# A change to a kernel

A Trainium2 kernel in Tile for eight cores. Each change is traced through the code before it is run; then its result is given, and at the end why.

## The inputs

From the reference program:

~~~python
kernel_name = 'mk_conv_seq_d4_conv_nchw16_583793'
~~~

The reference program's inputs, by name, type and shape, before any split over the cores:

~~~text
x: bfloat16 [1, 16, 2048, 2048]
L0_conv_qw1: bfloat16 [1, 2048, 1, 2, 16]
L0_conv_qw2: bfloat16 [1, 2048, 1, 2, 16]
L0_conv_kw1: bfloat16 [1, 2048, 1, 2, 16]
L0_conv_kw2: bfloat16 [1, 2048, 1, 2, 16]
L0_conv_qdd: bfloat16 [1, 2048, 1, 16]
L0_conv_kdd: bfloat16 [1, 2048, 1, 16]
L0_conv_w: bfloat16 [1, 16, 16]
L1_conv_qw1: bfloat16 [1, 2048, 1, 2, 16]
L1_conv_qw2: bfloat16 [1, 2048, 1, 2, 16]
L1_conv_kw1: bfloat16 [1, 2048, 1, 2, 16]
L1_conv_kw2: bfloat16 [1, 2048, 1, 2, 16]
L1_conv_qdd: bfloat16 [1, 2048, 1, 16]
L1_conv_kdd: bfloat16 [1, 2048, 1, 16]
L1_conv_w: bfloat16 [1, 16, 16]
L2_conv_w: bfloat16 [1, 16, 16]
L2_conv_qw1: bfloat16 [1, 2048, 1, 2, 16]
L2_conv_qw2: bfloat16 [1, 2048, 1, 2, 16]
L2_conv_kw1: bfloat16 [1, 2048, 1, 2, 16]
L2_conv_kw2: bfloat16 [1, 2048, 1, 2, 16]
L2_conv_qdd: bfloat16 [1, 2048, 1, 16]
L2_conv_kdd: bfloat16 [1, 2048, 1, 16]
L3_conv_qw1: bfloat16 [1, 2048, 1, 2, 16]
L3_conv_qw2: bfloat16 [1, 2048, 1, 2, 16]
L3_conv_kw1: bfloat16 [1, 2048, 1, 2, 16]
L3_conv_kw2: bfloat16 [1, 2048, 1, 2, 16]
L3_conv_qdd: bfloat16 [1, 2048, 1, 16]
L3_conv_kdd: bfloat16 [1, 2048, 1, 16]
L3_conv_w: bfloat16 [1, 16, 16]
~~~

## The kernel

This version passes the check below.

~~~python
import numpy as np
from concourse import mybir
import concourse.bass as bass
from concourse.libnrt import PhysicalAddress
from concourse.replica_groups import get_dma_mask_from_physical, logical_to_physical_core_id
BF = mybir.dt.bfloat16
F32 = mybir.dt.float32
U32 = mybir.dt.uint32
ADD = mybir.AluOpType.add
MULT = mybir.AluOpType.mult
CORES = ("core_a", "core_b", "hbm")
CHUNKS = (32, 64, 64, 64, 32)
RB = 16
SB = 32
def input_shard_spec():
    spec = {"x": (None, None, None, CORES)}
    for l in range(4):
        for n in ("qw1", "qw2", "kw1", "kw2"):
            spec[f"L{l}_conv_{n}"] = (None, CORES, None, None, None)
        for n in ("qdd", "kdd"):
            spec[f"L{l}_conv_{n}"] = (None, CORES, None, None)
    return spec
def ap(t, offset, dims):
    a = t[tuple(slice(None) for _ in t.shape)] if not isinstance(t, bass.AP) else t
    return bass.AP(tensor=a.tensor, offset=a.offset + offset, ap=[list(d) for d in dims])
def kernel(tc, ins, outs):
    nc = tc.nc
    x, out = ins["x"], outs[0]
    T, S = out.shape[2], out.shape[3]
    TP, SL = T // 8, S // 8
    pid = nc.sync.partition_id()
    group = [list(range(8))]
    const = np.zeros((128, 32), np.float32)
    for p in range(128):
        const[p, p % 16] = 1.0
        const[p, 16 + (p // 16) % 2] = 1.0
    const_d = nc.inline_tensor(const, name="const_tab")
    with (
        tc.tile_pool(name="keep", bufs=1) as keep,
        tc.tile_pool(name="work", bufs=1) as work,
        tc.tile_pool(name="dram", bufs=1, space=bass.MemoryType.DRAM) as dram,
        tc.tile_pool(name="ps", bufs=4, space=bass.MemoryType.PSUM) as psum,
    ):
        diag = keep.tile([128, 16], BF, name="diag")
        nc.gpsimd.dma_start(out=diag[:], in_=const_d[:, 0:16])
        bexp = [keep.tile([128, SB, 128], BF, name=f"bexp{i}") for i in range(4)]
        aexp = [keep.tile([128, RB, 128], BF, name=f"aexp{i}") for i in range(4)]
        for t in bexp + aexp:
            nc.vector.memset(t[:].rearrange("p a b -> p (a b)").bitcast(U32), 0)
        c2b = [keep.tile([128, 2, SL, 16], BF, name=f"c2b{l}") for l in range(4)]
        c2a = [keep.tile([128, 2, 64, 16], BF, name=f"c2a{i}") for i in range(2)]
        for t in c2b + c2a:
            nc.vector.memset(t[:].rearrange("p a b c -> p (a b c)").bitcast(U32), 0)
        bd = [dram.tile([16, SL, 16], BF, name=f"bd{l}") for l in range(4)]
        am = [dram.tile([16, TP, 16], BF, name=f"am{l}") for l in range(4)]
        stage = [dram.tile([7, 128, nt * SL], BF, name=f"stage{i}") for i, nt in enumerate(CHUNKS)]
        ag = [dram.tile([8, 16, TP, 16], BF, name=f"ag{l}") for l in range(4)]
        with tc.tile_pool(name="prep", bufs=1) as prep:
            for l in range(4):
                for side in ("k", "q"):
                    w1 = ins[f"L{l}_conv_{side}w1"]
                    w2 = ins[f"L{l}_conv_{side}w2"]
                    dd = ins[f"L{l}_conv_{side}dd"]
                    R = w1.shape[1] // 8
                    w1t = prep.tile([128, R * 2], BF, name="w1t")
                    w2b = prep.tile([128, R, 2, 16], BF, name="w2b")
                    ddt = prep.tile([128, R], BF, name="ddt")
                    with nc.allow_non_contiguous_dma(reason="small transposed weight loads"):
                        for g in range(8):
                            ps = slice(16 * g, 16 * g + 16)
                            nc.sync.dma_start(out=w1t[ps], in_=ap(w1, g * R * 32, [[1, 16], [16, R * 2]]))
                            nc.sync.dma_start(out=ddt[ps], in_=ap(dd, g * R * 16, [[1, 16], [16, R]]))
                            nc.sync.dma_start(
                                out=w2b[ps].rearrange("p a b c -> p (a b c)"),
                                in_=ap(w2, g * R * 32, [[0, 16], [1, R * 32]]),
                            )
                    w1v = w1t[:].rearrange("p (r i) -> p r i", i=2)
                    u0 = prep.tile([128, R, 16], F32, name="u0")
                    u1 = prep.tile([128, R, 16], F32, name="u1")
                    shp = [128, R, 16]
                    nc.vector.tensor_tensor(out=u0[:], in0=w2b[:, :, 0, :], in1=w1v[:, :, 0:1].to_broadcast(shp), op=MULT)
                    nc.vector.tensor_tensor(out=u1[:], in0=w2b[:, :, 1, :], in1=w1v[:, :, 1:2].to_broadcast(shp), op=MULT)
                    nc.vector.tensor_tensor(out=u0[:], in0=u0[:], in1=u1[:], op=ADD)
                    db = diag[:].unsqueeze(1).to_broadcast(shp)
                    if side == "q":
                        wt = prep.tile([128, 16], BF, name="wt")
                        w = ins[f"L{l}_conv_w"]
                        for g in range(8):
                            nc.sync.dma_start(out=wt[16 * g:16 * g + 16], in_=w[0])
                        wd = prep.tile([128, 16], F32, name="wd")
                        nc.vector.tensor_tensor(out=wd[:], in0=wt[:], in1=diag[:], op=ADD)
                        nc.vector.tensor_tensor(out=u0[:], in0=u0[:], in1=wd[:].unsqueeze(1).to_broadcast(shp), op=ADD)
                    nc.vector.tensor_tensor(out=u1[:], in0=db, in1=ddt[:].unsqueeze(2).to_broadcast(shp), op=MULT)
                    cm = prep.tile([128, R, 16], BF, name="cm")
                    nc.vector.tensor_tensor(out=cm[:], in0=u0[:], in1=u1[:], op=ADD)
                    dst = bd[l] if side == "k" else am[l]
                    for g in range(8):
                        nc.sync.dma_start(out=dst[:, g * R:(g + 1) * R, :], in_=cm[16 * g:16 * g + 16])
                    if side == "k":
                        for h in range(8):
                            nc.sync.dma_start(out=c2b[l][16 * h:16 * h + 16, h % 2], in_=bd[l][:])
                    else:
                        with tc.collective(replica_groups=group, shared_outs=[ag[l][:]], sems=1) as cc:
                            inc = cc.remote_dma_broadcast_einops(
                                ag[l][:].rearrange("r m t n -> r m (t n)"),
                                am[l][:].rearrange("m t n -> m (t n)"),
                                remote_sem=cc.sems[0], repeat="R p f -> S p R f" if False else "R p f -> S R p f",
                            )
                            cc.wait_inc(cc.sems[0], inc, acquire=[ag[l][:]])
        buf = [work.tile([128, 64, SL], BF, name=f"buf{i}") for i in range(2)]
        ia = ib = ic = 0
        t0 = 0
        for ci, nt in enumerate(CHUNKS):
            for l in range(4):
                src, dst = buf[l % 2], buf[(l + 1) % 2]
                if l == 0:
                    for r in range(0, nt, RB):
                        for h in range(8):
                            nc.sync.dma_start(
                                out=src[16 * h:16 * h + 16, r:r + RB, :],
                                in_=ap(x, (h * TP + t0 + r) * SL, [[T * SL, 16], [SL, RB], [1, SL]]),
                            )
                ca = c2a[ic % 2]
                ic += 1
                for h in range(8):
                    nc.sync.dma_start(out=ca[16 * h:16 * h + 16, h % 2, 0:nt, :], in_=ag[l][h, :, t0:t0 + nt, :])
                def evac(first, o, p):
                    if first:
                        nc.scalar.copy(out=o, in_=p)
                    else:
                        nc.vector.tensor_tensor(out=o, in0=p, in1=o, op=ADD)
                def expand(e, c, n, r0):
                    for q in range(4):
                        ps = slice(32 * q, 32 * q + 32)
                        nc.gpsimd.tensor_copy(
                            out=e[ps, 0:n, 32 * q:32 * q + 32].rearrange("p r (e n) -> p r e n", e=2).bitcast(U32),
                            in_=c[ps, :, r0:r0 + n, :].rearrange("p e r n -> p r e n").bitcast(U32),
                        )
                def rows(first):
                    nonlocal ia
                    for r in range(0, nt, RB):
                        e = aexp[ia % 4]
                        ia += 1
                        expand(e, ca, RB, r)
                        for b in range(0, RB, 4):
                            pt = psum.tile([128, 4, SL], F32, name="pt")
                            for j in range(4):
                                nc.tensor.matmul(pt[:, j, :], lhsT=e[:, b + j, :], rhs=src[:, r + b + j, :], start=True, stop=True)
                            evac(first, dst[:, r + b:r + b + 4, :], pt[:])
                def cols(first):
                    nonlocal ib
                    npt = 1024 // nt
                    for s0 in range(0, SL, SB):
                        e = bexp[ib % 4]
                        ib += 1
                        expand(e, c2b[l], SB, s0)
                        step = min(npt, SB)
                        for b in range(0, SB, step):
                            pt = psum.tile([128, 1024], F32, name="pt")
                            pv = pt[:, 0:step * nt].rearrange("p (s t) -> p s t", t=nt)
                            for j in range(step):
                                nc.tensor.matmul(pv[:, j, :], lhsT=e[:, b + j, :], rhs=src[:, 0:nt, s0 + b + j], start=True, stop=True)
                            evac(first, dst[:, 0:nt, s0 + b:s0 + b + step].rearrange("p t s -> p s t"), pv)
                if l % 2 == 0:
                    rows(True)
                    cols(False)
                else:
                    cols(True)
                    rows(False)
            fin = buf[0]
            with tc.collective(replica_groups=group, shared_outs=[stage[ci][:]], sems=1, alternate_barrier_sems=True) as cc:
                for arm in tc.SwitchCoreId([mybir.EngineType.Pool], n=128):
                    rank = arm.logical % 8
                    if rank == 0:
                        cc.wait_entry_barrier(synchronizes=[stage[ci][:]])
                        cc.wait_inc(cc.sems[0], 3 * 16 + 4 * 8, acquire=[stage[ci][:]])
                        continue
                    tgt = logical_to_physical_core_id(arm.logical - rank, arm.node_id_4)
                    mask = get_dma_mask_from_physical(int(arm) % 128, tgt % 128)
                    cc.remote_dma(
                        stage[ci][rank - 1],
                        fin[:, 0:nt, :].rearrange("p t s -> p (t s)"),
                        remote_sem=cc.sems[0], pid=tgt % 8, routing_id=arm.pa.rid, dma_engine_mask=mask,
                    )
            for r in range(1, 8):
                for h in range(8):
                    nc.sync.dma_start(
                        out=ap(out, (h * TP + t0) * S + r * SL, [[T * S, 16], [S, nt], [1, SL]]),
                        in_=stage[ci][r - 1, 16 * h:16 * h + 16, :].rearrange("p (t s) -> p t s", s=SL),
                        cond=(pid == 0), cond_hint=True,
                    )
            for r in range(0, nt, RB):
                for h in range(8):
                    nc.sync.dma_start(
                        out=ap(out, (h * TP + t0 + r) * S, [[T * S, 16], [S, RB], [1, SL]]),
                        in_=fin[16 * h:16 * h + 16, r:r + RB, :],
                        cond=(pid == 0), cond_hint=True,
                    )
            t0 += nt
~~~

## The check

Each version is built for the chip and then run in the instruction-level simulator with its race detector on. The run must end, and the outputs must be finite and agree with the reference within bounds. A version can fail by a data race, a semaphore race, a deadlock, NaN or inf, wrong values, a read of memory that it has not written, or a refusal by the build. The simulator fills memory that was never written with NaN and refuses most reads of bytes that still belong to an earlier tile. Tile gives a tile its slot at its first write; tiles of one tag take their slots in the order in which the code first writes them, while other ready work may be reordered; a deadlock over slots is found when the kernel is built.

## Change 1, to the kernel above

~~~diff
--- before.py
+++ after.py
@@ -10,8 +10,11 @@
 MULT = mybir.AluOpType.mult
 CORES = ("core_a", "core_b", "hbm")
 CHUNKS = (32, 64, 64, 64, 32)
+LOCAL = False
 RB = 16
-SB = 32
+SB = 16
+NB = 3
+HG = 4
 def input_shard_spec():
     spec = {"x": (None, None, None, CORES)}
     for l in range(4):
@@ -23,177 +26,265 @@
 def ap(t, offset, dims):
     a = t[tuple(slice(None) for _ in t.shape)] if not isinstance(t, bass.AP) else t
     return bass.AP(tensor=a.tensor, offset=a.offset + offset, ap=[list(d) for d in dims])
+def merge(a, b, lag):
+    res = list(a[:lag])
+    ia, ib = lag, 0
+    while ia < len(a) or ib < len(b):
+        if ib < len(b):
+            res.append(b[ib])
+            ib += 1
+        if ia < len(a):
+            res.append(a[ia])
+            ia += 1
+    return res
 def kernel(tc, ins, outs):
     nc = tc.nc
     x, out = ins["x"], outs[0]
     T, S = out.shape[2], out.shape[3]
     TP, SL = T // 8, S // 8
+    R = TP
     pid = nc.sync.partition_id()
     group = [list(range(8))]
-    const = np.zeros((128, 32), np.float32)
-    for p in range(128):
-        const[p, p % 16] = 1.0
-        const[p, 16 + (p // 16) % 2] = 1.0
-    const_d = nc.inline_tensor(const, name="const_tab")
     with (
         tc.tile_pool(name="keep", bufs=1) as keep,
-        tc.tile_pool(name="work", bufs=1) as work,
         tc.tile_pool(name="dram", bufs=1, space=bass.MemoryType.DRAM) as dram,
-        tc.tile_pool(name="ps", bufs=4, space=bass.MemoryType.PSUM) as psum,
+        tc.tile_pool(name="ps", bufs=2, space=bass.MemoryType.PSUM) as psum,
     ):
-        diag = keep.tile([128, 16], BF, name="diag")
-        nc.gpsimd.dma_start(out=diag[:], in_=const_d[:, 0:16])
         bexp = [keep.tile([128, SB, 128], BF, name=f"bexp{i}") for i in range(4)]
-        aexp = [keep.tile([128, RB, 128], BF, name=f"aexp{i}") for i in range(4)]
-        for t in bexp + aexp:
-            nc.vector.memset(t[:].rearrange("p a b -> p (a b)").bitcast(U32), 0)
+        aexp = [keep.tile([128, RB, 128], BF, name=f"aexp{i}") for i in range(2)]
         c2b = [keep.tile([128, 2, SL, 16], BF, name=f"c2b{l}") for l in range(4)]
         c2a = [keep.tile([128, 2, 64, 16], BF, name=f"c2a{i}") for i in range(2)]
-        for t in c2b + c2a:
-            nc.vector.memset(t[:].rearrange("p a b c -> p (a b c)").bitcast(U32), 0)
+        buf = [keep.tile([128, 64, SL], BF, name=f"buf{i}") for i in range(2)]
         bd = [dram.tile([16, SL, 16], BF, name=f"bd{l}") for l in range(4)]
         am = [dram.tile([16, TP, 16], BF, name=f"am{l}") for l in range(4)]
-        stage = [dram.tile([7, 128, nt * SL], BF, name=f"stage{i}") for i, nt in enumerate(CHUNKS)]
         ag = [dram.tile([8, 16, TP, 16], BF, name=f"ag{l}") for l in range(4)]
+        sp = [dram.tile([128, 8, SL], BF, name=f"sp{j}") for j in range(TP // 8)]
+        def load_x(X, r, t):
+            for h in range(8):
+                nc.sync.dma_start(
+                    out=X[16 * h:16 * h + 16, r:r + RB, :],
+                    in_=ap(x, (h * TP + t) * SL, [[T * SL, 16], [SL, RB], [1, SL]]),
+                )
         with tc.tile_pool(name="prep", bufs=1) as prep:
+            w1s = prep.tile([128, 8, 2, 2, 16], BF, name="w1s")
+            w2s = prep.tile([128, 8, 2, 2, 16], BF, name="w2s")
+            dds = prep.tile([128, 8, 2, 16], BF, name="dds")
+            wb = prep.tile([128, 4, 256], BF, name="wb")
+            wi = prep.tile([128, 4, 256], F32, name="wi")
+            def memz(eng, t):
+                n = len(t.shape)
+                v = t[:].rearrange("p a b -> p (a b)") if n == 3 else t[:].rearrange("p a b c -> p (a b c)")
+                eng.memset(v.bitcast(U32), 0)
             for l in range(4):
-                for side in ("k", "q"):
-                    w1 = ins[f"L{l}_conv_{side}w1"]
-                    w2 = ins[f"L{l}_conv_{side}w2"]
-                    dd = ins[f"L{l}_conv_{side}dd"]
-                    R = w1.shape[1] // 8
-                    w1t = prep.tile([128, R * 2], BF, name="w1t")
-                    w2b = prep.tile([128, R, 2, 16], BF, name="w2b")
-                    ddt = prep.tile([128, R], BF, name="ddt")
-                    with nc.allow_non_contiguous_dma(reason="small transposed weight loads"):
-                        for g in range(8):
-                            ps = slice(16 * g, 16 * g + 16)
-                            nc.sync.dma_start(out=w1t[ps], in_=ap(w1, g * R * 32, [[1, 16], [16, R * 2]]))
-                            nc.sync.dma_start(out=ddt[ps], in_=ap(dd, g * R * 16, [[1, 16], [16, R]]))
-                            nc.sync.dma_start(
-                                out=w2b[ps].rearrange("p a b c -> p (a b c)"),
-                                in_=ap(w2, g * R * 32, [[0, 16], [1, R * 32]]),
+                for k, side in enumerate("kq"):
+                    e = nc.sync if k == 0 else nc.scalar
+                    i = 2 * l + k
+                    for t, n in ((w1s, "w1"), (w2s, "w2"), (dds, "dd")):
+                        w = 64 if n != "dd" else 32
+                        o = t[:, i].rearrange("p a b c -> p (a b c)") if n != "dd" else t[:, i].rearrange("p a b -> p (a b)")
+                        e.dma_start(out=o, in_=ap(ins[f"L{l}_conv_{side}{n}"], 0, [[w, 128], [1, w]]))
+                nc.scalar.dma_start(out=wb[:, l, :], in_=ap(ins[f"L{l}_conv_w"], 0, [[0, 128], [1, 256]]))
+                if l == 0:
+                    for r in range(0, CHUNKS[0], RB):
+                        load_x(buf[0], r, r)
+            memz(nc.vector, c2b[0])
+            for t in bexp + c2a + aexp:
+                memz(nc.gpsimd, t)
+            def compact(l, k):
+                i = 2 * l + k
+                v = nc.vector
+                u0 = prep.tile([128, 2, 16, 16], F32, name="u0")
+                u1 = prep.tile([128, 2, 16, 16], F32, name="u1")
+                cm = prep.tile([128, 2, 256], BF, name="cm", bufs=2)
+                shp = [128, 2, 16, 16]
+                for j, u in enumerate((u0, u1)):
+                    v.tensor_tensor(
+                        out=u[:],
+                        in0=w2s[:, i, :, j, :].unsqueeze(2).to_broadcast(shp),
+                        in1=w1s[:, i, :, j, :].unsqueeze(3).to_broadcast(shp), op=MULT,
+                    )
+                f0 = u0[:].rearrange("p r m n -> p r (m n)")
+                f1 = u1[:].rearrange("p r m n -> p r (m n)")
+                if k:
+                    v.tensor_copy(out=wi[:, l, :], in_=wb[:, l, :])
+                    v.tensor_scalar_add(wi[:, l, 0:256:17], wi[:, l, 0:256:17], 1.0)
+                    v.tensor_tensor(out=f0, in0=f0, in1=wi[:, l, :].unsqueeze(1).to_broadcast([128, 2, 256]), op=ADD)
+                v.tensor_tensor(out=f1[:, :, 0:256:17], in0=f1[:, :, 0:256:17], in1=dds[:, i], op=ADD)
+                v.tensor_tensor(out=cm[:], in0=f0, in1=f1, op=ADD)
+                dst = am[l] if k else bd[l]
+                for r in range(2):
+                    nc.sync.dma_start(
+                        out=ap(dst, r * 16, [[32, 128], [R * 16, 16], [1, 16]]),
+                        in_=cm[:, r, :].rearrange("p (m n) -> p m n", n=16),
+                    )
+                if not k:
+                    for h in range(8):
+                        nc.scalar.dma_start(out=c2b[l][16 * h:16 * h + 16, h % 2], in_=bd[l][:])
+            compact(0, 1)
+            compact(0, 0)
+            for l in range(1, 4):
+                compact(l, 1)
+                memz(nc.vector if l != 2 else nc.gpsimd, c2b[l])
+                compact(l, 0)
+        def gather():
+            with tc.collective(replica_groups=group, shared_outs=[a[:] for a in ag], sems=4) as cg:
+                for l in range(4):
+                    inc = cg.remote_dma_broadcast_einops(
+                        ag[l][:].rearrange("r m t n -> r m (t n)"), am[l][:].rearrange("m t n -> m (t n)"),
+                        remote_sem=cg.sems[l], repeat="R p f -> S R p f",
+                    )
+                    cg.wait_inc(cg.sems[l], inc, acquire=[ag[l][:]])
+        if not LOCAL:
+            gather()
+        with tc.tile_pool(name="stage", bufs=1) as stp:
+            stg = [stp.tile([128, HG, 7, SL], BF, name=f"stg{i}") for i in range(NB)]
+            cm_ = cc = None
+            if not LOCAL:
+                cm_ = tc.collective(replica_groups=group, shared_outs=[st[:] for st in stg], sems=2 * NB)
+                cc = cm_.__enter__()
+            nround = 0
+            def one_round(j, hh):
+                nonlocal nround
+                k = nround
+                nround += 1
+                b = k % NB
+                st = stg[b]
+                if not LOCAL:
+                    for arm in tc.SwitchCoreId([mybir.EngineType.Pool], n=128):
+                        rank = arm.logical % 8
+                        if rank == 0:
+                            if k >= NB:
+                                cc.remote_sem_update_broadcast(cc.sems[NB + b], release=[st[:]])
+                                cc.wait_inc(cc.sems[NB + b], 2, acquire=[st[:]])
+                            else:
+                                cc.wait_entry_barrier(synchronizes=[st[:]])
+                            cc.wait_inc(cc.sems[b], HG * (3 * 16 + 4 * 8), acquire=[st[:]])
+                            continue
+                        tgt = logical_to_physical_core_id(arm.logical - rank, arm.node_id_4)
+                        mask = get_dma_mask_from_physical(int(arm) % 128, tgt % 128)
+                        if k >= NB:
+                            cc.wait_inc(cc.sems[NB + b], 2, block_collective=True)
+                        for i in range(HG):
+                            cc.remote_dma(
+                                st[:, i, rank - 1, :],
+                                sp[j][16 * (hh + i):16 * (hh + i) + 16].rearrange("m t s -> (m t) s"),
+                                remote_sem=cc.sems[b], pid=tgt % 8, routing_id=arm.pa.rid, dma_engine_mask=mask,
                             )
-                    w1v = w1t[:].rearrange("p (r i) -> p r i", i=2)
-                    u0 = prep.tile([128, R, 16], F32, name="u0")
-                    u1 = prep.tile([128, R, 16], F32, name="u1")
-                    shp = [128, R, 16]
-                    nc.vector.tensor_tensor(out=u0[:], in0=w2b[:, :, 0, :], in1=w1v[:, :, 0:1].to_broadcast(shp), op=MULT)
-                    nc.vector.tensor_tensor(out=u1[:], in0=w2b[:, :, 1, :], in1=w1v[:, :, 1:2].to_broadcast(shp), op=MULT)
-                    nc.vector.tensor_tensor(out=u0[:], in0=u0[:], in1=u1[:], op=ADD)
-                    db = diag[:].unsqueeze(1).to_broadcast(shp)
-                    if side == "q":
-                        wt = prep.tile([128, 16], BF, name="wt")
-                        w = ins[f"L{l}_conv_w"]
-                        for g in range(8):
-                            nc.sync.dma_start(out=wt[16 * g:16 * g + 16], in_=w[0])
-                        wd = prep.tile([128, 16], F32, name="wd")
-                        nc.vector.tensor_tensor(out=wd[:], in0=wt[:], in1=diag[:], op=ADD)
-                        nc.vector.tensor_tensor(out=u0[:], in0=u0[:], in1=wd[:].unsqueeze(1).to_broadcast(shp), op=ADD)
-                    nc.vector.tensor_tensor(out=u1[:], in0=db, in1=ddt[:].unsqueeze(2).to_broadcast(shp), op=MULT)
-                    cm = prep.tile([128, R, 16], BF, name="cm")
-                    nc.vector.tensor_tensor(out=cm[:], in0=u0[:], in1=u1[:], op=ADD)
-                    dst = bd[l] if side == "k" else am[l]
-                    for g in range(8):
-                        nc.sync.dma_start(out=dst[:, g * R:(g + 1) * R, :], in_=cm[16 * g:16 * g + 16])
-                    if side == "k":
-                        for h in range(8):
-                            nc.sync.dma_start(out=c2b[l][16 * h:16 * h + 16, h % 2], in_=bd[l][:])
+                for i in range(HG):
+                    nc.sync.dma_start(
+                        out=ap(out, ((hh + i) * TP + 8 * j) * S + SL, [[T * S, 16], [S, 8], [1, 7 * SL]]),
+                        in_=st[:, i].rearrange("p r s -> p (r s)"),
+                        cond=(pid == 0), cond_hint=True,
+                    )
+            pending = []
+            ia = ib = ic = 0
+            nexp = 0
+            def expand(e, c, n, r0):
+                nonlocal nexp
+                eng = "pdpapdpa"[nexp % 8]
+                nexp += 1
+                for q in range(4):
+                    ps = slice(32 * q, 32 * q + 32)
+                    o = e[ps, 0:n, 32 * q:32 * q + 32].rearrange("p r (e n) -> p r e n", e=2)
+                    i = c[ps, :, r0:r0 + n, :].rearrange("p e r n -> p r e n")
+                    if eng == "p":
+                        nc.gpsimd.tensor_copy(out=o.bitcast(U32), in_=i.bitcast(U32))
+                    elif eng == "d":
+                        nc.vector.tensor_copy(out=o, in_=i)
                     else:
-                        with tc.collective(replica_groups=group, shared_outs=[ag[l][:]], sems=1) as cc:
-                            inc = cc.remote_dma_broadcast_einops(
-                                ag[l][:].rearrange("r m t n -> r m (t n)"),
-                                am[l][:].rearrange("m t n -> m (t n)"),
-                                remote_sem=cc.sems[0], repeat="R p f -> S p R f" if False else "R p f -> S R p f",
-                            )
-                            cc.wait_inc(cc.sems[0], inc, acquire=[ag[l][:]])
-        buf = [work.tile([128, 64, SL], BF, name=f"buf{i}") for i in range(2)]
-        ia = ib = ic = 0
-        t0 = 0
-        for ci, nt in enumerate(CHUNKS):
-            for l in range(4):
-                src, dst = buf[l % 2], buf[(l + 1) % 2]
-                if l == 0:
-                    for r in range(0, nt, RB):
+                        nc.scalar.copy(out=o, in_=i)
+            def evac(first, o, p):
+                if first:
+                    nc.scalar.copy(out=o, in_=p)
+                else:
+                    nc.vector.tensor_tensor(out=o, in0=p, in1=o, op=ADD)
+            def get_psum(first):
+                return psum.tile([128, 1024], F32, name="pf" if first else "pg")
+            class Layer:
+                def __init__(self, ci, l):
+                    self.ci, self.l, self.nt, self.t0 = ci, l, CHUNKS[ci], sum(CHUNKS[:ci])
+                    X, Y = buf[ci % 2], buf[1 - ci % 2]
+                    self.src, self.dst = (X, Y) if l % 2 == 0 else (Y, X)
+                    self.ca = None
+                def load(self):
+                    nonlocal ic
+                    if self.ca is None:
+                        self.ca = c2a[ic % 2]
+                        ic += 1
                         for h in range(8):
                             nc.sync.dma_start(
-                                out=src[16 * h:16 * h + 16, r:r + RB, :],
-                                in_=ap(x, (h * TP + t0 + r) * SL, [[T * SL, 16], [SL, RB], [1, SL]]),
+                                out=self.ca[16 * h:16 * h + 16, h % 2, 0:self.nt, :],
+                                in_=ag[self.l][h, :, self.t0:self.t0 + self.nt, :],
                             )
-                ca = c2a[ic % 2]
-                ic += 1
-                for h in range(8):
-                    nc.sync.dma_start(out=ca[16 * h:16 * h + 16, h % 2, 0:nt, :], in_=ag[l][h, :, t0:t0 + nt, :])
-                def evac(first, o, p):
-                    if first:
-                        nc.scalar.copy(out=o, in_=p)
-                    else:
-                        nc.vector.tensor_tensor(out=o, in0=p, in1=o, op=ADD)
-                def expand(e, c, n, r0):
-                    for q in range(4):
-                        ps = slice(32 * q, 32 * q + 32)
-                        nc.gpsimd.tensor_copy(
-                            out=e[ps, 0:n, 32 * q:32 * q + 32].rearrange("p r (e n) -> p r e n", e=2).bitcast(U32),
-                            in_=c[ps, :, r0:r0 + n, :].rearrange("p e r n -> p r e n").bitcast(U32),
+                def row(self, r):
+                    nonlocal ia
+                    first = self.l % 2 == 0
+                    self.load()
+                    e = aexp[ia % 2]
+                    ia += 1
+                    expand(e, self.ca, RB, r)
+                    for b in range(0, RB, 4):
+                        pt = get_psum(first)
+                        pv = pt[:].rearrange("p (t s) -> p t s", s=SL)
+                        for j in range(4):
+                            nc.tensor.matmul(pv[:, j, :], lhsT=e[:, b + j, :], rhs=self.src[:, r + b + j, :], start=True, stop=True)
+                        evac(first, self.dst[:, r + b:r + b + 4, :], pv)
+                    if self.l == 3:
+                        self.finish(r)
+                def finish(self, r):
+                    t = self.t0 + r
+                    for j in range(t // 8, (t + RB) // 8):
+                        nc.sync.dma_start(out=sp[j][:], in_=self.dst[:, 8 * j - self.t0:8 * j - self.t0 + 8, :], cond=(pid != 0), cond_hint=True)
+                        pending.extend((j, hh) for hh in range(0, 8, HG))
+                    for h in range(8):
+                        nc.sync.dma_start(
+                            out=ap(out, (h * TP + t) * S, [[T * S, 16], [S, RB], [1, SL]]),
+                            in_=self.dst[16 * h:16 * h + 16, r:r + RB, :],
+                            cond=(pid == 0), cond_hint=True,
                         )
-                def rows(first):
-                    nonlocal ia
-                    for r in range(0, nt, RB):
-                        e = aexp[ia % 4]
-                        ia += 1
-                        expand(e, ca, RB, r)
-                        for b in range(0, RB, 4):
-                            pt = psum.tile([128, 4, SL], F32, name="pt")
-                            for j in range(4):
-                                nc.tensor.matmul(pt[:, j, :], lhsT=e[:, b + j, :], rhs=src[:, r + b + j, :], start=True, stop=True)
-                            evac(first, dst[:, r + b:r + b + 4, :], pt[:])
-                def cols(first):
+                    if self.ci + 1 < len(CHUNKS) and r < CHUNKS[self.ci + 1]:
+                        load_x(self.src, r, self.t0 + self.nt + r)
+                    if r + RB == self.nt and self.ci + 1 < len(CHUNKS):
+                        for rr in range(self.nt, CHUNKS[self.ci + 1], RB):
+                            load_x(self.src, rr, self.t0 + self.nt + rr)
+                def col(self, s0):
                     nonlocal ib
-                    npt = 1024 // nt
-                    for s0 in range(0, SL, SB):
-                        e = bexp[ib % 4]
-                        ib += 1
-                        expand(e, c2b[l], SB, s0)
-                        step = min(npt, SB)
-                        for b in range(0, SB, step):
-                            pt = psum.tile([128, 1024], F32, name="pt")
-                            pv = pt[:, 0:step * nt].rearrange("p (s t) -> p s t", t=nt)
-                            for j in range(step):
-                                nc.tensor.matmul(pv[:, j, :], lhsT=e[:, b + j, :], rhs=src[:, 0:nt, s0 + b + j], start=True, stop=True)
-                            evac(first, dst[:, 0:nt, s0 + b:s0 + b + step].rearrange("p t s -> p s t"), pv)
-                if l % 2 == 0:
-                    rows(True)
-                    cols(False)
-                else:
-                    cols(True)
-                    rows(False)
-            fin = buf[0]
-            with tc.collective(replica_groups=group, shared_outs=[stage[ci][:]], sems=1, alternate_barrier_sems=True) as cc:
-                for arm in tc.SwitchCoreId([mybir.EngineType.Pool], n=128):
-                    rank = arm.logical % 8
-                    if rank == 0:
-                        cc.wait_entry_barrier(synchronizes=[stage[ci][:]])
-                        cc.wait_inc(cc.sems[0], 3 * 16 + 4 * 8, acquire=[stage[ci][:]])
-                        continue
-                    tgt = logical_to_physical_core_id(arm.logical - rank, arm.node_id_4)
-                    mask = get_dma_mask_from_physical(int(arm) % 128, tgt % 128)
-                    cc.remote_dma(
-                        stage[ci][rank - 1],
-                        fin[:, 0:nt, :].rearrange("p t s -> p (t s)"),
-                        remote_sem=cc.sems[0], pid=tgt % 8, routing_id=arm.pa.rid, dma_engine_mask=mask,
-                    )
-            for r in range(1, 8):
-                for h in range(8):
-                    nc.sync.dma_start(
-                        out=ap(out, (h * TP + t0) * S + r * SL, [[T * S, 16], [S, nt], [1, SL]]),
-                        in_=stage[ci][r - 1, 16 * h:16 * h + 16, :].rearrange("p (t s) -> p t s", s=SL),
-                        cond=(pid == 0), cond_hint=True,
-                    )
-            for r in range(0, nt, RB):
-                for h in range(8):
-                    nc.sync.dma_start(
-                        out=ap(out, (h * TP + t0 + r) * S, [[T * S, 16], [S, RB], [1, SL]]),
-                        in_=fin[16 * h:16 * h + 16, r:r + RB, :],
-                        cond=(pid == 0), cond_hint=True,
-                    )
-            t0 += nt
+                    first = self.l % 2 == 1
+                    nt = self.nt
+                    e = bexp[ib % 4]
+                    ib += 1
+                    expand(e, c2b[self.l], SB, s0)
+                    pt = get_psum(first)
+                    pv = pt[:, 0:SB * nt].rearrange("p (s t) -> p s t", t=nt)
+                    for j in range(SB):
+                        nc.tensor.matmul(pv[:, j, :], lhsT=e[:, j, :], rhs=self.src[:, 0:nt, s0 + j], start=True, stop=True)
+                    evac(first, self.dst[:, 0:nt, s0:s0 + SB].rearrange("p t s -> p s t"), pv)
+                def rows(self):
+                    return [lambda r=r: self.row(r) for r in range(0, self.nt, RB)]
+                def cols(self):
+                    return [lambda s=s: self.col(s) for s in range(0, SL, SB)]
+            def run(units, total):
+                nonlocal credit
+                for u in units:
+                    u()
+                    credit += rate
+                    while credit >= 1 and pending:
+                        one_round(*pending.pop(0))
+                        credit -= 1
+                    credit = min(credit, 1.0)
+            credit = 0.0
+            rate = 0.0
+            carry = []
+            for ci, nt in enumerate(CHUNKS):
+                L = [Layer(ci, l) for l in range(4)]
+                run(merge(carry, L[0].rows(), min(2, len(carry))), 0)
+                rate = len(pending) / (2 * SL // SB * 2 + 2 * nt // RB)
+                run(merge(L[0].cols(), L[1].cols(), 2), 0)
+                run(merge(L[1].rows(), L[2].rows(), 1), 0)
+                run(merge(L[2].cols(), L[3].cols(), 2), 0)
+                carry = L[3].rows()
+            run(carry, 0)
+            while pending:
+                one_round(*pending.pop(0))
+            if cm_ is not None:
+                cm_.__exit__(None, None, None)
~~~

### Trace

1. Hunks in order.
 - Constants: `SB` 32 to 16, new `NB = 3`, `HG = 4`, `LOCAL = False`.
 - New `merge(a, b, lag)` interleaves two unit lists.
 - The const table and `diag` go. `aexp` shrinks to 2. `buf` moves to `keep`. DRAM `stage` is replaced by DRAM `sp` plus SBUF `stg`.
 - PSUM: one tag with 4 buffers becomes tags `pf` and `pg` with 2 each.
 - Weight prep is rewritten around `compact` with positions on partitions. Four gather collectives become one with 4 semaphores.
 - A second collective with `sems=2 * NB` stays open over the whole compute, with `one_round` inside.
 - `expand` is spread over Pool, DVE and ACT. Layers become row and column units run in merged order, and the buffer parity depends on `ci`.

2. Sizes. `CHUNKS` sums to 256, so TP = 256. The old `pt` shapes `[128, 4, SL]` and `[128, 1024]`, and the old writes of 8 groups into `bd[l]`, fit SL = 256. PSUM: 1024 fp32 = 4 KiB = 2 banks, times 2 tags times 2 buffers = 8 banks, exactly full. SBUF `keep`: bexp 4×4096, aexp 2×4096, c2b 4×16384, c2a 2×4096, buf 2×32768 = 163840 bytes. `stg` is 3×4×7×256×2 = 43008, total 206848. The Trainium skill's SBUF page gives about 208 KiB usable, so it fits by about 6,000 bytes. `prep` (about 14.5 KiB) is closed before `stage` opens.

3. Weight algebra. Each partition holds 2 positions: 64 elements of w1, 64 of w2, 32 of dd, and 128×2 = 256. `u[p,r,m,n] = w2[n]*w1[m]`, as the old code had with m on partitions. The diagonal slice `0:256:17` has 16 entries (0, 17, ..., 255), matching `dds[:, i]` of [128, 2, 16]. `wi` gains the 1.0 that `diag` used to add. The store `[[32, 128], [R * 16, 16], [1, 16]]` at offset `r * 16` puts position 2p+r at element (2p+r)·16 of row m; R·16 = 4096 is the row of `bd`/`am`. Every element is written once.

4. Are the zeros in place before use? `memz(nc.vector, c2b[0])` precedes `compact(0, 0)`; for l ≥ 1 `memz` stands before `compact(l, 0)`, which writes parity h%2. `bexp`, `aexp` and `c2a` are zeroed once, and `expand` overwrites only the 32-wide diagonal blocks. Old contents of c2a beyond `nt` are not read, since rows stop at `self.nt`.

5. `expand` engines. DVE and ACT copies are bf16 SBUF to SBUF, one tensor input, starting at partitions 0, 32, 64, 96; Pool keeps the U32 view. No PSUM operand goes to Pool. The DVE evacuation adds one PSUM and one SBUF operand, so the two-SBUF-input quadrant rule does not apply.

6. PSUM writes. Rows: four matmuls of 256 columns, two per bank. Columns: SB·nt = 1024 or 512 columns, 64 or 32 at a time, never across a 512 edge. Each uses `start=True` on its own columns and none accumulates, so a cleared bit does no harm. Bank sharing between engines is ordered per tile.

7. Unit order, L0/L1 columns with lag 2: a0, a1, b0, a2, b1, ... L1 column i reads Y columns of block i, finished by all L0 rows and a_i. It overwrites X block i, which a_i already read; later a's read other blocks. Last b15 follows a15. L1/L2 rows with lag 1: a0, b0, a1, b1. L2 row r reads the final X row and overwrites Y row r after L1 row r read it. L1 columns were all emitted earlier. L2/L3 columns repeat the first case.

8. Chunk boundary. L3 writes X and reads Y. `finish(r)` reloads Y rows r with the next chunk's x; the next chunk's X is `buf[(ci+1) % 2]`, that same Y. Is a row still needed? L3 columns all ran before `carry`, and row r is read just before the reload. Merge for 32 to 64: a0, a1, b0, b1, b2, b3. Rows 32 and 48 are loaded at `r + RB == self.nt`, within a1, before b2. For 64 to 64: a0, a1, b0, a2, b1, a3, b2, b3; each b_i follows a_i. b_i overwrites old X rows after `finish` traced its output DMAs, which Tile orders as WAR. For 64 to 32 only r < 32 is loaded. `ic` alternates 0, 1, 0, 1, so the two layers in any merge hold different c2a tiles.

9. Output mapping. `sp[j]` is [128, 8, SL]; partitions 16h..16h+15 become 128 rows (m, t) in `st[:, i, rank - 1, :]`. The store has offset ((hh+i)·TP + 8j)·S + SL and dims 16, 8, 7·SL, with the 7 ranks contiguous. Both sides have 128·1792 elements in the same order. The ranks of the two patterns differ, 3-D against 2-D: is that refused? The skill's DMA page reports measured DMAs whose sides are split differently, and 16 divides both slow dims. Whether the builder compares shapes is not shown; a residual risk.

10. Who writes `sp` before the send? `finish` with `cond=(pid != 0)`; only ranks 1 to 7 send. Rank 0 never reads its unwritten `sp`, and the other ranks never read their `stg`, by `cond=(pid == 0)`. `pending` is extended after that write, so each round follows its producer.

11. Semaphores. There are 32·2 = 64 rounds. Each sender issues HG = 4 DMAs; the old constant 3·16 + 4·8 = 80 per DMA set becomes 320, as written. Round 0 uses sems[0] after the entry barrier; rounds 1 and 2 use their own. Round 3 reuses slot 0: rank 0 runs `remote_sem_update_broadcast(cc.sems[NB + b], release=[st[:]])`, and senders take `cc.wait_inc(cc.sems[NB + b], 2, block_collective=True)` first. Can round 3 data fill round 0's wait? No: the credit follows rank 0's round 0 wait and the DMAs that read the slot. Can two credits pile up? The credit for round 6 follows all 320 increments of round 3, which senders post after consuming the earlier credit. Round 63 (slot 0) leaves no unmatched credit. That a broadcast adds exactly 2, to rank 0 also, is in unseen code; rank 0's own matching `wait_inc` is consistent with a group broadcast.

12. Cycle? Rank 0's Pool waits for senders in round k; senders need only the round k credit, issued just before that wait, and their own compute. The credit needs output DMAs of round k-3, whose data already arrived. No loop.

13. Barriers. `alternate_barrier_sems` disappears. It served repeated collectives where only rank 0 received. Now there is one such collective, preceded by an all-to-all gather: its `wait_inc` counts are met only with data from every core, each sent after its own entry. A second entry signal therefore cannot meet an earlier entry wait. Stage bytes alias `prep`; the entry barrier with `synchronizes=[st[:]]` and `shared_outs` stands in front of remote writes. It is called for three rounds, each naming another tile.

14. Weighing. No index, capacity or ordering fault closed to a failure. The riskiest new access is the remote write into a reused `stg` slot, closed by the credit with `release=[st[:]]` and the senders' `wait_inc`. Residual risk lies in the credit amount, the repeated entry barrier and the builder's view of the 3-D/2-D store. The forecast is a pass.

Verdict before the run: it passes the check (chance of passing: 72 in 100).

### Result

The version passed the check.

## Why change 1 passed

A near version produced NaN or inf:

~~~text
concourse.bass_interp.WorkerFailure: Worker process crashed during simulation: 1 (exit code 1), 2 (exit code 1), 3 (exit code 1), 4 (exit code 1), 5 (exit code 1), 6 (exit code 1), 7 (exit code 1), 8 (exit code 1)
Worker 1 raised bass_rust.NonfiniteError: ag0_126 has 8192 nan elements, 100%
(The other workers' errors are in this exception's `raised`, and on stderr.)
~~~

From that version to this one:

~~~diff
--- before.py
+++ after.py
@@ -11,5 +11,5 @@
 CORES = ("core_a", "core_b", "hbm")
 CHUNKS = (32, 64, 64, 64, 32)
-LOCAL = True
+LOCAL = False
 RB = 16
 SB = 16
@@ -140,8 +140,4 @@
             stg = [stp.tile([128, HG, 7, SL], BF, name=f"stg{i}") for i in range(NB)]
             cm_ = cc = None
-            for st in stg:
-                nc.gpsimd.memset(st[:].rearrange('p a b c -> p (a b c)').bitcast(U32), 0)
-            for a in ag:
-                nc.sync.dma_start(out=a[0], in_=am[0][:])
             if not LOCAL:
                 cm_ = tc.collective(replica_groups=group, shared_outs=[st[:] for st in stg], sems=2 * NB)
~~~

Each layer reads `ag[self.l][h, :, self.t0:self.t0 + self.nt, :]` for all eight `h`, but a core computes only its own `am[l]`. The other seven slots therefore need a writer on another core. `if not LOCAL: gather()` pushes every core's `am[l]` into every `ag[l]`, and `cg.wait_inc(cg.sems[l], inc, acquire=[ag[l][:]])` makes the later reads wait for the count. That call itself stalls no engine; the later accesses to the buffer wait.

The near version set `LOCAL = True`, so `gather` did not run. The only writer of `ag` was `nc.sync.dma_start(out=a[0], in_=am[0][:])`: slot 0, with layer 0's table. The message names `ag0_126` with 8192 NaN elements, and one load of the first chunk holds 16·32·16 = 8192, so the read was likely slot `h` = 1 in chunk 0. The rule comes from the check: the simulator fills memory that was never written with NaN.

The `stg` reuse is held by `release=[st[:]]` on rank 0 and `cc.wait_inc(cc.sems[NB + b], 2, block_collective=True)` on the senders. The near version skipped those sends and credits and does not test them.

On a chip. No chip run of this version is shown, and a pass in the simulator leaves that open.

The trace in hindsight. The outcome was right; step 11 carries the slot-reuse argument. No step asks who writes `ag[l]` slots 1 to 7, where the near version failed; step 13 only assumes the gather delivers.

Step 12 is false: "Rank 0's Pool waits for senders in round k". That `wait_inc` lacks `block_collective=True`, so it only declares; the `st` reads wait.

Step 9's store shapes, step 11's credit of 2 and step 13's repeated entry barrier rested on unseen code; the pass settles them for build and simulator only.

To carry over. When a change puts a gather behind a flag, check the flag's value and that every slot the loads index has a writer. Read a plain `wait_inc` as ordering accesses to its `acquire=` buffers, not as stopping an engine.
